# A change to a kernel

A Trainium2 kernel in raw Bass. Each change is traced through the code before it is run; then its result is given, and at the end why.

## The inputs

From the reference program:

~~~python
kernel_name = 'mk_seq_preln_d1_jaxref_r4_537309'
_drawn_inputs = setup_inputs
def setup_inputs(seed: int=0):
    np.random.seed(seed)
    _w = jnp.asarray
    def _L0_attn_setup():
        import jax, jax.numpy as jnp
        import numpy as np
        B, T, E, H = (2, 512, 256, 16)
        D = E // H
        key = jax.random.key(seed)
        k = jax.random.split(key, 6)
        return {'x': jax.random.normal(k[0], (B, T, E), dtype=jnp.float32), 'w_att_val': jax.random.normal(k[1], (H, D, D), dtype=jnp.float32) * (6.0 / D) ** 0.5, 'wv_w': jax.random.normal(k[2], (E, E), dtype=jnp.float32) * E ** (-0.5), 'wv_b': jnp.zeros((E,), dtype=jnp.float32), 'out_w': jax.random.normal(k[3], (E, E), dtype=jnp.float32) * E ** (-0.5), 'out_b': jnp.zeros((E,), dtype=jnp.float32)}
    _L0_attn_in = _L0_attn_setup()
    def _L0_ffn_setup():
        import jax, jax.numpy as jnp
        import numpy as np
        BLOCK = 16
        _GRID = jnp.array([0.0, 0.5, 1.0, 1.5, 2.0, 3.0, 4.0, 6.0], dtype=jnp.float32)
        _MID = jnp.array([0.25, 0.75, 1.25, 1.75, 2.5, 3.5, 5.0], dtype=jnp.float32)
        def fp4_quant_dequant(x):
            shape = x.shape
            xb = x.reshape(shape[:-1] + (shape[-1] // BLOCK, BLOCK))
            scale = jnp.max(jnp.abs(xb), axis=-1, keepdims=True) / 6.0
            scale = jnp.maximum(scale, jnp.float32(1e-12))
            xn = xb / scale
            idx = jnp.searchsorted(_MID, jnp.abs(xn))
            q = _GRID[idx] * jnp.sign(xn) * scale
            return q.reshape(shape)
        def fp4_linear(x, w):
            xq = fp4_quant_dequant(x)
            wq = fp4_quant_dequant(w)
            return jnp.einsum('bsk,nk->bsn', xq, wq)
        key = jax.random.key(seed)
        k1, k2, k3, k4 = jax.random.split(key, 4)
        H, I = (256, 704)
        x = jax.random.normal(k1, (4, 1024, H), dtype=jnp.float32)
        w_gate = jax.random.normal(k2, (I, H), dtype=jnp.float32) * 0.02
        w_up = jax.random.normal(k3, (I, H), dtype=jnp.float32) * 0.02
        w_down = jax.random.normal(k4, (H, I), dtype=jnp.float32) * 0.02
        return {'x': x, 'w_gate': w_gate, 'w_up': w_up, 'w_down': w_down}
    _L0_ffn_in = _L0_ffn_setup()
    _d = {'L0_attn_x': _L0_attn_in['x'], 'L0_attn_w_att_val': _L0_attn_in['w_att_val'], 'L0_attn_wv_w': _L0_attn_in['wv_w'], 'L0_attn_wv_b': _L0_attn_in['wv_b'], 'L0_attn_out_w': _L0_attn_in['out_w'], 'L0_attn_out_b': _L0_attn_in['out_b'], 'L0_ffn_w_gate': _L0_ffn_in['w_gate'], 'L0_ffn_w_up': _L0_ffn_in['w_up'], 'L0_ffn_w_down': _L0_ffn_in['w_down']}
    _x0 = _d['L0_attn_x']
    _d['L0_attn_x'] = jax.random.normal(jax.random.fold_in(jax.random.key(seed), 1), (16, 512, 256), dtype=_x0.dtype)
    del _x0
    return _d
def setup_inputs(seed=0):
    import zlib
    import numpy as np
    out = dict(_drawn_inputs(seed))
    spreads = {'L0_attn_wv_b': (0.0, 0.1), 'L0_attn_out_b': (0.0, 0.1)}
    factors = {}
    for name, (base, spread) in spreads.items():
        noise = np.random.default_rng([zlib.crc32(name.encode()), seed]).standard_normal(out[name].shape)
        drawn = base * np.exp(spread * noise) if base else spread * noise
        out[name] = jnp.asarray(drawn.astype(out[name].dtype))
    for name, factor in factors.items():
        out[name] = (out[name] * factor).astype(out[name].dtype)
    return out
~~~

## The kernel

This version passes the check below. Parts that the changes do not touch are left out, as marked.

~~~python
import concourse.bass as bass
from concourse import mybir
from contextlib import ExitStack
F32 = mybir.dt.float32
F32R = mybir.dt.float32r
U32 = mybir.dt.uint32
I32 = mybir.dt.int32
ALU = mybir.AluOpType
ACT = mybir.ActivationFunctionType
AX = mybir.AxisListType
P = 128
B, T, E = 16, 512, 256
H, D = 16, 16
I = 704
TT = T // P
TILES = B * TT
HALVES = E // P
HH = H // HALVES
QUAD = 4
QUADS = H // QUAD
BLK = 16
VW = 32
KM = 96
KS = KM + 2
# ... lines 25 to 37 left out
def fp4_quantize(dve, src, out, work, magnitude, scale, inverse, step, done):
# ... lines 39 to 41 left out
    dve.tensor_reduce(scale, f, AX.X, ALU.max, apply_absolute_value=True).then_inc(step, 1)
# ... lines 43 to 53 left out
    dve.tensor_scalar(magnitude.bitcast(I32), magnitude.bitcast(I32), float(ROUND_ADD), float(ROUND_MIN),
                      ALU.add, ALU.max).then_inc(step, 1)
    dve.wait_ge(step, done + 6)
    dve.tensor_tensor(work, work, magnitude, ALU.add).then_inc(step, 1)
    dve.wait_ge(step, done + 7)
    dve.tensor_tensor(work, work, magnitude, ALU.subtract).then_inc(step, 1)
    dve.wait_ge(step, done + 8)
# ... lines 61 to 72 stand in the diff
        def sb(name, shape, dt=F32, ctx=whole):
            return ctx.enter_context(nc.sbuf_tensor(name, shape, dt))
        x_all = sb("x_all", [P, TILES, E])
        ident = sb("ident", [P, P])
# ... lines 77 to 80 left out
        minus_half = sb("minus_half", [P, TT])
        eps = sb("eps", [P, TT])
        with ExitStack() as prep:
            tiles = dict(
# ... lines 85 to 88 left out
                v_bias=sb("v_bias", [P, E], F32, prep),
# ... lines 90 to 99 left out
def weights_block(nc, ctx, x, w_att, wv_w, wv_b, out_w, out_b, w_gate, w_up, w_down,
                  x_all, ident, minus_half, eps, gate_up_T, down_T, out_T, out_bias,
                  qw_high, qw_low, vw_high, vw_low, v_bias):
    def sb(name, shape, dt=F32):
        return ctx.enter_context(nc.sbuf_tensor(name, shape, dt))
    def sem(name):
        return ctx.enter_context(nc.semaphore(name))
    NGU = 2 * I // P
# ... lines 108 to 117 left out
    scale = sb("scale", [P, NGU * E // BLK])
# ... lines 119 to 121 left out
        sem(n) for n in ("x_loaded", "gu_loaded", "dn_loaded", "vw_loaded", "ow_loaded",
                         "qw_loaded", "bias_loaded"))
    consts, qw_zero, ident_made = sem("consts"), sem("qw_zero"), sem("ident_made")
# ... lines 125 to 138 left out
        for k, (at, width) in enumerate(FK):
            turns.append((dn[:, n, at:at + width], down_T[0:width, k, n * P:(n + 1) * P], 2 * FP4_STEPS, None))
    with nc.Block() as block:
# ... lines 142 to 185 left out
        def _(pe):
            pe.wait_ge(ident_made, 1)
            for n, (src, dst, steps, other) in enumerate(turns):
# ... lines 189 to 194 left out
                rows = dst.shape[0]
# ... lines 196 to 224 left out
def prepare_block(nc, ctx, x_all, ident, minus_half, eps, x_split, q_split, values,
                  qw_high, qw_low, vw_high, vw_low, v_bias):
    def sb(name, shape, dt=F32):
        return ctx.enter_context(nc.sbuf_tensor(name, shape, dt))
    def sem(name):
        return ctx.enter_context(nc.semaphore(name))
    def pair(name, shape, dt=F32):
        return [sb(f"{name}{u}", shape, dt) for u in range(2)]
    stats = pair("stats", [P, TT, 6])
    mean_var = pair("mean_var", [P, TT, 2])
    rstd = pair("rstd", [P, TT])
# ... lines 236 to 405 stand in the diff
    def pb(name, shape):
        return ctx.enter_context(nc.psum_tensor(name, shape, F32))
    def sem(name):
# ... lines 409 to 414 stand in the diff
    o_rows = sb("o_rows", [P, TT, E])
    o_T = [sb(f"o_T{a}", [P, T]) for a in range(HALVES)]
    neg_max = [sb(f"neg_max{u}", [P, QUAD * TT]) for u in range(2)]
    max_cols = [sb(f"max_cols{u}", [P, 2 * QUAD * TT]) for u in range(2)]
    max_turned = [sb(f"max_turned{u}", [P, 2 * QUAD * TT]) for u in range(2)]
    recip = sb("recip", [P, TT, QUAD])
    scores = [pb(f"scores{u}", [P, 2, T]) for u in range(2)]
    max_bank = [pb(f"max_bank{u}", [P, T]) for u in range(2)]
    pv = pb("pv", [P, T])
    misc = pb("misc", [P, T])
    stack_loaded = [sem(f"stack_loaded{g}") for g in range(QUADS)]
# ... lines 426 to 432 stand in the diff
        sem(n) for n in ("s_ready", "p_ready", "pv_done", "pv_saved"))
    misc_ready, misc_used, recip_done = sem("misc_ready"), sem("misc_used"), sem("recip_done")
    LAST = B * QUADS - 1
    def use(kind, b):
        if isinstance(b, int) and b == 0:
            return {"rows0": 0, "rows1": 1, "rows2": 2}[kind]
# ... lines 439 to 461 stand in the diff
                a, h0 = g * QUAD // HH, g * QUAD % HH
                for k in range(4):
                    src = q_split[bass.ds(b, 1), a, k // 2, :, h0:h0 + QUAD, :]
                    sp.dma_start(q_stack[g][D * k:D * k + D, :, :].bitcast(F32), src.rearrange("o d h t -> (o d) h t"))\
                      .then_inc(stack_loaded[g], 16)
                for k in range(2):
                    src = x_split[bass.ds(b, 1), a, :, :, h0:h0 + QUAD, :]
# ... lines 469 to 477 stand in the diff
                    sp.dma_start(max_rows[bass.ds(i, 1), :, r, :].rearrange("o c t -> (o c) t"),
                                 max_turned[g % 2][32 * r:32 * r + 32, :]).then_inc(max_stored, 16)
                sp.wait_ge(max_stored, 16 * TT * (i + 1))
                sp.dma_start(q_stack[g][96:KS, :, :].bitcast(F32),
                             max_rows[bass.ds(i, 1)].rearrange("o (l h s) r t -> (o l) h (s r t)", l=2, h=QUAD))\
                  .then_inc(max_loaded[g], 16)
            def quad(b, g, last):
                i = QUADS * b + g
                if not last:
                    sp.wait_ge(s_ready, 8 * i + 8)
                    load_stacks(b + 1, g)
# ... lines 489 to 495 stand in the diff
                load_values(0, g)
            load_maxima(0, 0, 0)
# ... lines 498 to 504 left out
        def _(pe):
            def max_scores(i, b, g, h, tiles, start):
                if h == 0 and tiles[0] == 0:
                    pe.wait_ge(stack_loaded[g], STACK * (b + 1))
                for s in tiles:
                    k = QUAD * TT * i + TT * h + s
                    if not (start and h == 0 and s < 2):
                        pe.wait_ge(m_used, k - 1)
                    pe.matmul(max_bank[s % 2][:, :], q_stack[g][0:KM, h, s * P:(s + 1) * P],
                              x_stack[g][0:KM, h, :], start=True, stop=True).then_inc(m_ready, 1)
            def key_scores(i, g, j, u, start):
                if not (start and j == 0):
                    pe.wait_ge(p_ready, 8 * i + 2 * j + u - 1)
                for k in range(2):
                    h = 2 * u + k
                    m = pe.matmul(scores[u][:, k, :], x_stack[g][0:KS, h, j * P:(j + 1) * P],
                                  q_stack[g][0:KS, h, :], start=True, stop=True)
                m.then_inc(s_ready, 1)
# ... lines 523 to 529 stand in the diff
                    m = pe.matmul(pv[VW * h:VW * h + VW, :], v[g][:, j, h, :], probs[j][:, h, :],
                                  start=(j == 0), stop=(j == TT - 1))
                m.then_inc(pv_done, 1)
            def other(kind, b):
                k = use(kind, b)
                if not (isinstance(k, int) and k == 0):
                    pe.wait_ge(misc_used, k)
                if kind[:4] == "rows":
                    g = int(kind[4])
                    pe.wait_ge(pv_saved, QUADS * (b - (g == 3)) + g + 1)
                    for s in range(TT):
                        m = pe.transpose(misc[:, s * P:(s + 1) * P], pv_rows[g % 2][:, s * P:(s + 1) * P],
                                         ident[:, :])
                elif kind[:4] == "turn":
                    a = int(kind[4])
                    for s in range(TT):
                        m = pe.transpose(misc[:, s * P:(s + 1) * P], o_rows[:, s, a * P:(a + 1) * P],
                                         ident[:, :])
                else:
                    for s in range(2):
                        t = 2 * int(kind[4]) + s
                        for a in range(HALVES):
                            m = pe.matmul(misc[:, s * E:(s + 1) * E], o_T[a][:, t * P:(t + 1) * P],
                                          out_T[:, a, :], start=(a == 0), stop=(a == HALVES - 1))
                m.then_inc(misc_ready, 1)
            def quad(b, g, first, last):
                i = QUADS * b + g
                start = first and g == 0
# ... lines 558 to 580 stand in the diff
                for g in range(QUADS):
                    quad(b, g, False, False)
            for g in range(QUADS):
                quad(B - 1, g, False, True)
            weigh_values(LAST, B - 1, QUADS - 1, TT - 1, False)
            for kind in ("rows3", "turn0", "turn1", "proj0", "proj1"):
# ... lines 587 to 594 stand in the diff
                    act.activation(probs[j][:, 2 * u:2 * u + 2, :], scores[u][:, :, :], ACT.Exp)\
                       .then_inc(p_ready, 1)
            def save(i, g, start):
                act.wait_ge(pv_done, TT * i + TT)
                act.activation(pv_rows[g % 2][:, :], pv[:, :], ACT.Copy).then_inc(pv_saved, 1)
            def turn(kind, b):
                act.wait_ge(misc_ready, use(kind, b) + 1)
                act.activation(o_T[int(kind[4])][:, :], misc[:, :], ACT.Copy).then_inc(misc_used, 1)
# ... lines 603 to 614 stand in the diff
                for g in range(QUADS):
                    quad(b, g, False)
            save(LAST, QUADS - 1, False)
            turn("turn0", B)
# ... lines 619 to 671 stand in the diff
                for g in range(QUADS):
                    quad(b, g, False, False)
# ... lines 674 to 680 stand in the diff
    def pb(name, shape):
        return ctx.enter_context(nc.psum_tensor(name, shape, F32))
    def sem(name):
        return ctx.enter_context(nc.semaphore(name))
    def pair(name, shape, dt=F32):
        return [sb(f"{name}{u}", shape, dt) for u in range(2)]
    stats, mean_var, rstd = pair("f_stats", [P, 6]), pair("f_mean_var", [P, 2]), pair("f_rstd", [P, 1])
    xn, xq, x_T = pair("f_xn", [P, E]), pair("f_xq", [P, E]), pair("f_x_T", [P, HALVES, P])
# ... lines 689 to 698 left out
    f_bn, f_mv, f_base, f_rstd, f_xn = (sem(n) for n in ("f_bn", "f_mv", "f_base", "f_rstd", "f_xn"))
    x_step, x_mag_done, x_quantized = sem("x_step"), sem("x_mag_done"), sem("x_quantized")
    h_step, h_mag_done, h_quantized = sem("h_step"), sem("h_mag_done"), sem("h_quantized")
    x_turned, x_moved, gu_made, gate_done, h_made, h_turned, h_moved, y_made, y_added = (
        sem(n) for n in ("f_x_turned", "f_x_moved", "gu_made", "gate_done", "h_made", "h_turned",
# ... lines 704 to 724 stand in the diff
            def deviation(n, u):
                pool.wait_ge(f_mv, n + 1)
                wait(pool, f_xn, n - 1)
# ... lines 728 to 732 left out
            def scale_back(n, level, scale, out, step, freed, freed_by, done):
                pool.wait_ge(step, S * (n + 1))
                wait(pool, freed, freed_by)
                pool.tensor_tensor(blocks(out), blocks(level), spread(scale, BLK), ALU.mult).then_inc(done, 1)
            def body(n, u):
                if exists(n):
                    scale_back(n, h_level[u][:, :], h_scale[u][:, :], hq[u][:, :], h_step,
                               h_turned, 2 * (n - 1), h_quantized)
                if exists(n + 3):
                    scale_back(n + 3, x_level[1 - u][:, :], x_scale[1 - u][:, :], xq[1 - u][:, :], x_step,
# ... lines 743 to 749 stand in the diff
                wait(dve, freed, n - 1)
                dve.tensor_reduce(scale, blocks(src), AX.X, ALU.max, apply_absolute_value=True)\
                   .then_inc(step, 1)
            def scale_of(n, scale, step):
                dve.wait_ge(step, S * n + 1)
                dve.tensor_scalar(scale, scale, 1.0 / 6.0, SCALE_MIN, ALU.mult, ALU.max).then_inc(step, 1)
# ... lines 756 to 771 left out
            def body(n, u):
# ... lines 773 to 810 left out
                if exists(n - 2):
                    dve.wait_ge(y_made, n - 1)
                    at = x_all[:, bass.ds(n - 2, 1), :].rearrange("p o e -> p (o e)")
# ... lines 814 to 823 left out
                    unshift(m, xs[3], xs[4], x_step)
                if has_stats:
# ... lines 826 to 832 stand in the diff
                act.wait_ge(step, S * n + 4)
                act.activation(mag, units, ACT.Abs, scale=2.0 ** 22).then_inc(done, 1)
            def body(n, u):
                if exists(n + 2):
                    act.wait_ge(x_turned, n + 3)
                    act.activation(x_T[u][:, :, :], x_bank[:, :, :], ACT.Copy).then_inc(x_moved, 1)
# ... lines 839 to 848 left out
                if exists(n - 1):
                    for k in range(2):
# ... lines 851 to 853 left out
                        a = act.activation(h_T[1 - u][:, 4 * k:4 * k + full, :], h_bank[k][:, 0:full, :],
                                           ACT.Copy)
                        a.then_inc(h_moved, 1)
                        if full < len(slices):
# ... lines 858 to 864 stand in the diff
            def turn_x(n, u):
                pe.wait_ge(x_quantized, n + 1)
                wait(pe, x_moved, n)
                for a in range(HALVES):
                    m = pe.transpose(x_bank[:, a, :], xq[u][:, a * P:(a + 1) * P], ident[:, :])
                m.then_inc(x_turned, 1)
# ... lines 871 to 896 left out
            def body(n, u):
                if exists(n + 2):
                    turn_x(n + 2, u)
                if exists(n - 1):
                    turn_h(n - 1, 1 - u)
                if exists(n + 1):
# ... lines 903 to 909 stand in the diff
            with sp.Fori(0, TILES) as n:
                sp.wait_ge(y_added, n + 1)
                sp.dma_start(rows[:, bass.ds(n, 1), :], x_all[:, bass.ds(n, 1), :]).then_inc(stored, 16)
            sp.wait_ge(stored, 16 * TILES)
# ... lines 914 to 934 left out
~~~

## The check

Each version is built for the chip and then run in the instruction-level simulator with its race detector on. The run must end, and the outputs must be finite and agree with the reference within bounds. A version can fail by a data race, a semaphore race, a deadlock, NaN or inf, wrong values, a read of memory that it has not written, or a refusal by the build. The simulator fills memory that was never written with NaN and refuses most reads of bytes that still belong to an earlier tile. The race detector takes semaphore waits and drains, with what follows from them, as order. Queue order serves between TensorE's matmuls and transposes, except in the row-tile case below; on another engine it does not order a compute instruction's write after an earlier compute instruction's read, whatever the distance. It also counts as data races, when nothing orders them, two engines on one PSUM bank and 32-partition quadrant, reads included; two matmuls from different row tiles of one tiling mode into one bank and quadrant; and two Pool instructions in which different Q7 cores both read or both write the same 16 partitions, the cores being counted from each operand's start partition. A wait on an engine's compute instruction covers its earlier compute instructions. Most reads of SBUF or PSUM bytes last written under another tensor's name are refused, padding included.

## Change 1, to the kernel above

~~~diff
--- before.py
+++ after.py
@@ -61,12 +61,23 @@
     dve.tensor_tensor(blocks(out), blocks(work), spread(scale, BLK), ALU.mult).then_inc(step, 1)
     return done + 9
 FP4_STEPS = 9
+def wait(eng, semaphore, count):
+    if not (isinstance(count, int) and count <= 0):
+        eng.wait_ge(semaphore, count)
+def rounds(eng, body, first, loop, last):
+    for n in range(first, 2 * loop[0]):
+        body(n, n % 2)
+    with eng.Fori(*loop) as b:
+        for u in range(2):
+            body(2 * b + u, u)
+    for n in range(2 * loop[1], last):
+        body(n, n % 2)
 def build(nc, x, w_att, wv_w, wv_b, out_w, out_b, w_gate, w_up, w_down, out):
     def dram(name, shape, dt):
         return nc.dram_tensor(name, shape, dt, kind="Internal").ap()
     x_split = dram("x_split", [B, HALVES, 2, D, HH, T], F32)
     q_split = dram("q_split", [B, HALVES, 2, D, HH, T], F32)
-    values = dram("values", [B, TT, P, H * VW], F32)
+    values = dram("values", [B, TT, P, E], F32)
     max_rows = dram("max_rows", [B * QUADS, 2 * QUAD * TT, TT, 32], F32)
     whole = ExitStack()
     with whole:
@@ -236,170 +247,163 @@
     xn = pair("xn", [P, TT, E])
     xh, xl = pair("xh", [P, HALVES, T], F32R), pair("xl", [P, HALVES, T], F32R)
     qh, ql = pair("qh", [P, HALVES, T], F32R), pair("ql", [P, HALVES, T], F32R)
-    v = pair("v", [P, TT, H, VW])
+    v = pair("v", [P, TT, E])
     turn_bank = [[ctx.enter_context(nc.psum_tensor(f"xt{u}{a}", [P, T], F32)) for a in range(HALVES)]
                  for u in range(2)]
     q_bank = [ctx.enter_context(nc.psum_tensor(f"qb{a}", [P, T], F32)) for a in range(HALVES)]
     v_bank = [ctx.enter_context(nc.psum_tensor(f"vb{a}", [P, E], F32)) for a in range(2)]
-    consts, bn_done, mv_done, rstd_base, rstd_done = (
-        sem(n) for n in ("p_consts", "bn_done", "mv_done", "rstd_base", "rstd_done"))
+    bn_done, mv_done, rstd_base, rstd_done = (
+        sem(n) for n in ("bn_done", "mv_done", "rstd_base", "rstd_done"))
     xn_done, x_turned, xh_done, xl_done = (sem(n) for n in ("xn_done", "x_turned", "xh_done", "xl_done"))
     q_made, qh_done, ql_done, v_made, v_done = (
         sem(n) for n in ("q_made", "qh_done", "ql_done", "v_made", "v_done"))
-    stored = [sem(f"stored{u}") for u in range(2)]
-    STORES = 5 * 16
+    x_stored = [sem(f"x_stored{u}") for u in range(2)]
+    q_stored = [sem(f"q_stored{u}") for u in range(2)]
+    v_stored = [sem(f"v_stored{u}") for u in range(2)]
+    ROUNDS = (-3, (1, B // 2 - 2), B)
+    def exists(n):
+        return not isinstance(n, int) or 0 <= n < B
+    def stored(n, u, per_batch):
+        return (n - u) * (per_batch * 8) + per_batch * 16
     with nc.Block() as block:
         @block.gpsimd
         def _(pool):
-            for u in range(2):
-                pool.memset(v[u][:, :, :, D:VW], 0.0).then_inc(consts, 1)
-            for u in range(2):
-                pool.wait_ge(consts, 2)
-                pool.memset(v[u][:, :, :, D:D + 1], 1.0).then_inc(consts, 1)
-            def batch(n, u):
-                pool.wait_ge(mv_done, TT * n + TT)
-                pool.tensor_tensor(rstd[u][:, :], mean_var[u][:, :, 1], eps[:, :], ALU.add)\
-                    .then_inc(rstd_base, 1)
-                pool.wait_ge(rstd_base, n + 1)
-                pool.tensor_tensor(rstd[u][:, :], rstd[u][:, :], minus_half[:, :], ALU.pow)\
-                    .then_inc(rstd_done, 1)
-            with pool.Fori(0, B // 2) as b:
-                for u in range(2):
-                    batch(2 * b + u, u)
+            def body(n, u):
+                m, w = n + 3, 1 - u
+                if exists(m):
+                    pool.wait_ge(mv_done, TT * m + TT)
+                    wait(pool, xn_done, TT * (m - 1))
+                    pool.tensor_tensor(rstd[w][:, :], mean_var[w][:, :, 1], eps[:, :], ALU.add)\
+                        .then_inc(rstd_base, 1)
+                    pool.wait_ge(rstd_base, m + 1)
+                    pool.tensor_tensor(rstd[w][:, :], rstd[w][:, :], minus_half[:, :], ALU.pow)\
+                        .then_inc(rstd_done, 1)
+            rounds(pool, body, *ROUNDS)
         @block.vector
         def _(dve):
-            def statistics(n, u):
-                for s in range(TT):
-                    dve.bn_stats(stats[u][:, s, :], x_all[:, bass.ds(n * TT + s, 1), :]).then_inc(bn_done, 1)
-            def mean_variance(u):
-                for s in range(TT):
-                    dve.bn_aggr(mean_var[u][:, s, :], stats[u][:, s, :]).then_inc(mv_done, 1)
-            def normalize(n, u, first):
+            def low_x(n, u):
+                wait(dve, x_stored[u], stored(n - 2, u, 2) if not isinstance(n, int) or n >= 2 else 0)
+                for a in range(HALVES):
+                    dve.wait_ge(xh_done, HALVES * n + a + 1)
+                    dve.tensor_tensor(xl[u][:, a, :], turn_bank[u][a][:, :],
+                                      xh[u][:, a, :].bitcast(F32), ALU.subtract).then_inc(xl_done, 1)
+            def normalize(n, u):
                 dve.wait_ge(rstd_done, n + 1)
-                if not first:
-                    dve.wait_ge(x_turned, HALVES * (n - 1))
+                wait(dve, x_turned, HALVES * (n - 1))
                 for s in range(TT):
                     dve.tensor_scalar(xn[u][:, s, :].rearrange("p (a d h) -> p a d h", d=D, h=HH),
                                       x_all[:, bass.ds(n * TT + s, 1), :]
                                       .rearrange("p o (a h d) -> p (o a) d h", d=D, h=HH),
                                       mean_var[u][:, s, 0:1], rstd[u][:, s:s + 1],
                                       ALU.subtract, ALU.mult).then_inc(xn_done, 1)
-            def low_x(n, u, first, last):
-                if not last:
-                    dve.wait_ge(bn_done, TT * (n + 2))
-                if not first:
-                    dve.wait_ge(stored[u], stores_of(n - 2, u))
-                for a in range(HALVES):
-                    dve.wait_ge(xh_done, HALVES * n + a + 1)
-                    dve.tensor_tensor(xl[u][:, a, :], turn_bank[u][a][:, :],
-                                      xh[u][:, a, :].bitcast(F32), ALU.subtract).then_inc(xl_done, 1)
-            def low_q_and_values(n, u):
+            def statistics(n, u):
+                wait(dve, mv_done, TT * (n - 1))
+                for s in range(TT):
+                    dve.bn_stats(stats[u][:, s, :], x_all[:, bass.ds(n * TT + s, 1), :]).then_inc(bn_done, 1)
+            def low_q(n, u):
+                wait(dve, q_stored[u], stored(n - 2, u, 2) if not isinstance(n, int) or n >= 2 else 0)
                 for a in range(HALVES):
                     dve.wait_ge(qh_done, HALVES * n + a + 1)
                     dve.scalar_tensor_tensor(out=ql[u][:, a, :], in0=q_bank[a][:, :], scalar=D ** -0.5,
                                              in1=qh[u][:, a, :].bitcast(F32), op0=ALU.mult,
                                              op1=ALU.subtract).then_inc(ql_done, 1)
+            def take_values(n, u):
+                wait(dve, v_stored[u], stored(n - 2, u, 1) if not isinstance(n, int) or n >= 2 else 0)
                 for s in range(TT):
                     dve.wait_ge(v_made, TT * n + s + 1)
-                    dve.tensor_tensor(v[u][:, s, :, 0:D],
-                                      v_bank[s % 2][:, :].rearrange("p (h d) -> p h d", d=D),
-                                      v_bias[:, :].rearrange("p (h d) -> p h d", d=D),
-                                      ALU.add).then_inc(v_done, 1)
-            def stores_of(n, u):
-                return (n - u) * (STORES // 2) + STORES
-            def batch(n, u, start, last):
-                first = start
-                normalize(n, u, first)
-                if not (start and u == 0):
-                    low_q_and_values(n - 1, 1 - u)
-                if not last:
-                    statistics(n + 1, 1 - u)
-                low_x(n, u, first, last)
-                if not last:
+                    dve.tensor_tensor(v[u][:, s, :], v_bank[s % 2][:, :], v_bias[:, :], ALU.add)\
+                       .then_inc(v_done, 1)
+            def mean_variance(u):
+                for s in range(TT):
+                    dve.bn_aggr(mean_var[u][:, s, :], stats[u][:, s, :]).then_inc(mv_done, 1)
+            def body(n, u):
+                if exists(n + 3):
+                    statistics(n + 3, 1 - u)
+                if exists(n + 1):
+                    low_x(n + 1, 1 - u)
+                if exists(n + 2):
+                    if exists(n + 3):
+                        dve.wait_ge(bn_done, TT * (n + 4))
+                    normalize(n + 2, u)
+                if exists(n + 3):
+                    if not exists(n + 2):
+                        dve.wait_ge(bn_done, TT * (n + 4))
                     mean_variance(1 - u)
-            statistics(0, 0)
-            dve.wait_ge(consts, 4)
-            dve.wait_ge(bn_done, TT)
-            mean_variance(0)
-            batch(0, 0, True, False)
-            batch(1, 1, True, False)
-            with dve.Fori(1, B // 2 - 1) as b:
-                for u in range(2):
-                    batch(2 * b + u, u, False, False)
-            batch(B - 2, 0, False, False)
-            batch(B - 1, 1, False, True)
-            low_q_and_values(B - 1, 1)
+                if exists(n):
+                    low_q(n, u)
+                    take_values(n, u)
+            rounds(dve, body, *ROUNDS)
         @block.scalar
         def _(act):
-            def batch(n, u, first):
-                if not first:
-                    act.wait_ge(stored[u], (n - 2 - u) * (STORES // 2) + STORES)
-                for a in range(HALVES):
-                    act.wait_ge(x_turned, HALVES * n + a + 1)
-                    act.activation(xh[u][:, a, :], turn_bank[u][a][:, :], ACT.Copy).then_inc(xh_done, 1)
-                for a in range(HALVES):
-                    act.wait_ge(q_made, HALVES * n + a + 1)
-                    act.activation(qh[u][:, a, :], q_bank[a][:, :], ACT.Copy, scale=D ** -0.5)\
-                       .then_inc(qh_done, 1)
-            batch(0, 0, True)
-            batch(1, 1, True)
-            with act.Fori(1, B // 2) as b:
-                for u in range(2):
-                    batch(2 * b + u, u, False)
+            def body(n, u):
+                if exists(n + 1):
+                    wait(act, x_stored[1 - u], stored(n - 1, 1 - u, 2) if not isinstance(n, int) or n >= 1 else 0)
+                    for a in range(HALVES):
+                        act.wait_ge(x_turned, HALVES * (n + 1) + a + 1)
+                        act.activation(xh[1 - u][:, a, :], turn_bank[1 - u][a][:, :], ACT.Copy).then_inc(xh_done, 1)
+                if exists(n):
+                    wait(act, q_stored[u], stored(n - 2, u, 2) if not isinstance(n, int) or n >= 2 else 0)
+                    for a in range(HALVES):
+                        act.wait_ge(q_made, HALVES * n + a + 1)
+                        act.activation(qh[u][:, a, :], q_bank[a][:, :], ACT.Copy, scale=D ** -0.5)\
+                           .then_inc(qh_done, 1)
+            rounds(act, body, *ROUNDS)
         @block.tensor
         def _(pe):
-            def batch(n, u, start):
-                if not start:
-                    pe.wait_ge(xl_done, HALVES * (n - 1))
+            def turn(n, u):
+                wait(pe, xl_done, HALVES * (n - 1))
                 for a in range(HALVES):
                     for s in range(TT):
                         if a == 0:
                             pe.wait_ge(xn_done, TT * n + s + 1)
                         t = pe.transpose(turn_bank[u][a][:, s * P:(s + 1) * P],
-                                         xn[u][:, s, a * P:(a + 1) * P],
-                                         ident[:, :])
+                                         xn[u][:, s, a * P:(a + 1) * P], ident[:, :])
                     t.then_inc(x_turned, 1)
+            def products(n, u):
                 for a in range(HALVES):
                     pe.wait_ge(xl_done, HALVES * n + a + 1)
-                    if not (start and u == 0):
-                        pe.wait_ge(ql_done, HALVES * n + a + 1 - HALVES)
+                    wait(pe, ql_done, HALVES * (n - 1) + a + 1)
                     terms = [(qw_low, xl), (qw_low, xh), (qw_high, xl), (qw_high, xh)]
                     for k, (w, xs) in enumerate(terms):
                         m = pe.matmul(q_bank[a][:, :], w[:, a, :], xs[u][:, a, :],
                                       start=(k == 0), stop=(k == len(terms) - 1))
                     m.then_inc(q_made, 1)
                 for s in range(TT):
-                    if not (start and u == 0 and s < 2):
-                        pe.wait_ge(v_done, TT * n + s - 1)
+                    wait(pe, v_done, TT * n + s - 1)
                     terms = [(xs, w, a) for xs, w in ((xl, vw_low), (xl, vw_high), (xh, vw_low), (xh, vw_high))
                              for a in range(HALVES)]
                     for k, (xs, w, a) in enumerate(terms):
                         m = pe.matmul(v_bank[s % 2][:, :], xs[u][:, a, s * P:(s + 1) * P], w[:, a, :],
                                       start=(k == 0), stop=(k == len(terms) - 1))
                     m.then_inc(v_made, 1)
-            batch(0, 0, True)
-            batch(1, 1, True)
-            with pe.Fori(1, B // 2) as b:
-                for u in range(2):
-                    batch(2 * b + u, u, False)
+            def body(n, u):
+                if exists(n + 1):
+                    turn(n + 1, 1 - u)
+                if exists(n):
+                    products(n, u)
+            rounds(pe, body, *ROUNDS)
         @block.sync
         def _(sp):
             def rows(t, n, hl):
                 return t[bass.ds(n, 1), :, hl].rearrange("o a d h t -> (d h) (o a) t")
-            with sp.Fori(0, B // 2) as b:
-                for u in range(2):
-                    n = 2 * b + u
-                    sp.wait_ge(xl_done, HALVES * n + HALVES)
-                    sp.dma_start(rows(x_split, n, 0), xh[u][:, :, :].bitcast(F32)).then_inc(stored[u], 16)
-                    sp.dma_start(rows(x_split, n, 1), xl[u][:, :, :].bitcast(F32)).then_inc(stored[u], 16)
+            def body(n, u):
+                if exists(n + 1):
+                    m, w = n + 1, 1 - u
+                    sp.wait_ge(xl_done, HALVES * m + HALVES)
+                    sp.dma_start(rows(x_split, m, 0), xh[w][:, :, :].bitcast(F32)).then_inc(x_stored[w], 16)
+                    sp.dma_start(rows(x_split, m, 1), xl[w][:, :, :].bitcast(F32)).then_inc(x_stored[w], 16)
+                if exists(n):
                     sp.wait_ge(ql_done, HALVES * n + HALVES)
-                    sp.dma_start(rows(q_split, n, 0), qh[u][:, :, :].bitcast(F32)).then_inc(stored[u], 16)
-                    sp.dma_start(rows(q_split, n, 1), ql[u][:, :, :].bitcast(F32)).then_inc(stored[u], 16)
+                    sp.dma_start(rows(q_split, n, 0), qh[u][:, :, :].bitcast(F32)).then_inc(q_stored[u], 16)
+                    sp.dma_start(rows(q_split, n, 1), ql[u][:, :, :].bitcast(F32)).then_inc(q_stored[u], 16)
                     sp.wait_ge(v_done, TT * n + TT)
-                    sp.dma_start(values[bass.ds(n, 1)].rearrange("o s p c -> p (o s) c"),
-                                 v[u][:, :, :, :].rearrange("p s h c -> p s (h c)")).then_inc(stored[u], 16)
+                    sp.dma_start(values[bass.ds(n, 1)].rearrange("o s p c -> p (o s) c"), v[u][:, :, :])\
+                      .then_inc(v_stored[u], 16)
+            rounds(sp, body, *ROUNDS)
             for u in range(2):
-                sp.wait_ge(stored[u], STORES * (B // 2))
+                sp.wait_ge(x_stored[u], 32 * (B // 2))
+                sp.wait_ge(q_stored[u], 32 * (B // 2))
+                sp.wait_ge(v_stored[u], 16 * (B // 2))
 def attention_block(nc, ctx, x_all, ident, out_T, out_bias, x_split, q_split, values, max_rows):
     def sb(name, shape, dt=F32):
         return ctx.enter_context(nc.sbuf_tensor(name, shape, dt))
@@ -409,6 +413,7 @@
         return ctx.enter_context(nc.semaphore(name))
     q_stack = [sb(f"q_stack{g}", [P, QUAD, T], F32R) for g in range(QUADS)]
     x_stack = [sb(f"x_stack{g}", [P, QUAD, T], F32R) for g in range(QUADS)]
+    v_dense = [sb(f"v_dense{g}", [P, TT, QUAD * D]) for g in range(QUADS)]
     v = [sb(f"v_quad{g}", [P, TT, QUAD, VW]) for g in range(QUADS)]
     probs = [sb(f"probs{j}", [P, QUAD, T]) for j in range(TT)]
     pv_rows = [sb(f"pv_rows{u}", [P, T]) for u in range(2)]
@@ -426,7 +431,8 @@
     max_loaded = [sem(f"max_loaded{g}") for g in range(QUADS)]
     v_loaded = [sem(f"v_loaded{g}") for g in range(QUADS)]
     STACK = 6 * 16
-    consts, bias_added, max_stored = sem("a_consts"), sem("bias_added"), sem("max_stored")
+    zeros_set, ones_set, v_spread = sem("zeros_set"), sem("ones_set"), sem("v_spread")
+    bias_added, max_stored = sem("bias_added"), sem("max_stored")
     m_ready, m_used, m_split, m_low, m_turned = (
         sem(n) for n in ("m_ready", "m_used", "m_split", "m_low", "m_turned"))
     s_ready, p_ready, pv_done, pv_saved = (
@@ -439,23 +445,38 @@
         if isinstance(b, int) and b == B:
             order = ("rows3", "turn0", "turn1", "proj0", "proj1")
         else:
-            order = ("rows3", "turn0", "turn1", "rows0", "proj0", "proj1", "rows1", "rows2")
+            order = ("rows3", "turn0", "turn1", "proj0", "rows0", "proj1", "rows1", "rows2")
         return 8 * b - 5 + order.index(kind)
-    AFTER = {(0, 2): "rows3", (0, 3): "turn0", (1, 0): "turn1", (1, 2): "rows0",
-             (1, 3): "proj0", (2, 0): "proj1", (2, 2): "rows1", (3, 2): "rows2"}
+    IN_STEP = {(0, 2): "rows3", (0, 3): "turn0", (1, 0): "turn1", (1, 1): "proj0",
+               (1, 2): "rows0", (1, 3): "proj1", (2, 2): "rows1", (3, 2): "rows2"}
     def stands(kind, first):
         return kind is not None and not (first and kind in ("rows3", "turn0", "turn1", "proj0", "proj1"))
     with nc.Block() as block:
         @block.gpsimd
         def _(pool):
             for g in range(QUADS):
-                for t in (q_stack[g], x_stack[g]):
-                    pool.memset(t[64:96, :, :].bitcast(F32), 0.0).then_inc(consts, 1)
-                pool.memset(x_stack[g][96:KS, :, :].bitcast(F32), 1.0).then_inc(consts, 1)
-            pool.wait_ge(consts, 3 * QUADS)
-            with pool.Fori(0, TILES) as n:
-                at = x_all[:, bass.ds(n, 1), :].rearrange("p o e -> p (o e)")
+                pool.memset(x_stack[g][96:KS, :, :].bitcast(F32), 1.0).then_inc(ones_set, 1)
+            pool.wait_ge(ones_set, QUADS)
+            for g in range(QUADS):
+                pool.memset(v[g][:, :, :, D:VW], 0.0).then_inc(ones_set, 1)
+            pool.wait_ge(ones_set, 2 * QUADS)
+            for g in range(QUADS):
+                pool.memset(v[g][:, :, :, D:D + 1], 1.0).then_inc(ones_set, 1)
+            pool.wait_ge(ones_set, 3 * QUADS)
+            def quad(b, g, first):
+                i = QUADS * b + g
+                pool.wait_ge(v_loaded[g], 16 * (b + 1))
+                if not first:
+                    pool.wait_ge(pv_done, TT * (i - QUADS) + TT)
+                at = x_all[:, bass.ds(i, 1), :].rearrange("p o e -> p (o e)")
                 pool.tensor_tensor(at, at, out_bias[:, :], ALU.add).then_inc(bias_added, 1)
+                pool.tensor_copy(v[g][:, :, :, 0:D], v_dense[g][:, :, :].rearrange("p s (h d) -> p s h d", d=D))\
+                    .then_inc(v_spread, 1)
+            for g in range(QUADS):
+                quad(0, g, True)
+            with pool.Fori(1, B) as b:
+                for g in range(QUADS):
+                    quad(b, g, False)
         @block.sync
         def _(sp):
             def load_stacks(b, g):
@@ -469,9 +490,8 @@
                     sp.dma_start(x_stack[g][2 * D * k:2 * D * k + 2 * D, :, :].bitcast(F32),
                                  src.rearrange("o l d h t -> (o l d) h t")).then_inc(stack_loaded[g], 16)
             def load_values(b, g):
-                src = values[bass.ds(b, 1), :, :, g * QUAD * VW:(g + 1) * QUAD * VW]
-                sp.dma_start(v[g][:, :, :, :].rearrange("p s h c -> p s (h c)"),
-                             src.rearrange("o s p c -> p (o s) c")).then_inc(v_loaded[g], 16)
+                src = values[bass.ds(b, 1), :, :, g * QUAD * D:(g + 1) * QUAD * D]
+                sp.dma_start(v_dense[g][:, :, :], src.rearrange("o s p c -> p (o s) c")).then_inc(v_loaded[g], 16)
             def load_maxima(i, b, g):
                 sp.wait_ge(m_turned, i + 1)
                 for r in range(TT):
@@ -489,7 +509,7 @@
                 if not (last and g >= 2):
                     load_maxima(i + 2, b + (g + 2) // QUADS, (g + 2) % QUADS)
                 if not last:
-                    sp.wait_ge(pv_done, TT * i + TT)
+                    sp.wait_ge(v_spread, i + 1)
                     load_values(b + 1, g)
             for g in range(QUADS):
                 load_stacks(0, g)
@@ -523,7 +543,7 @@
             def weigh_values(i, b, g, j, start):
                 pe.wait_ge(p_ready, 8 * i + 2 * j + 2)
                 if j == 0:
-                    pe.wait_ge(v_loaded[g], 16 * (b + 1))
+                    pe.wait_ge(v_spread, i + 1)
                     if not start:
                         pe.wait_ge(pv_saved, i)
                 for h in range(QUAD):
@@ -558,23 +578,29 @@
                 ahead = not (last and g >= 2)
                 ab, ag = b + (g + 2) // QUADS, (g + 2) % QUADS
                 for j in range(TT):
+                    kind = IN_STEP.get((g, j))
+                    if stands(kind, first):
+                        other(kind, b)
                     if j == 0:
                         pe.wait_ge(max_loaded[g], 16 * (b + 1))
                     for u in range(2):
+                        if ahead:
+                            max_scores(i + 2, ab, ag, j, (u,), False)
                         key_scores(i, g, j, u, start)
-                        if ahead:
-                            max_scores(i + 2, ab, ag, j, (2 * u, 2 * u + 1), False)
+                    if ahead:
+                        max_scores(i + 2, ab, ag, j, (2,), False)
                     if j > 0:
                         weigh_values(i, b, g, j - 1, start)
                     elif not start:
                         weigh_values(i - 1, b - (g == 0), (g - 1) % QUADS, TT - 1, False)
-                    kind = AFTER.get((g, j))
-                    if stands(kind, first):
-                        other(kind, b)
-            pe.wait_ge(consts, 12)
+                    if ahead:
+                        max_scores(i + 2, ab, ag, j, (3,), False)
             for g in range(2):
+                pe.wait_ge(zeros_set, 2 * g + 2)
                 for h in range(QUAD):
                     max_scores(g, 0, g, h, range(TT), g == 0)
+            pe.wait_ge(zeros_set, 2 * QUADS)
+            pe.wait_ge(ones_set, 3 * QUADS)
             for g in range(QUADS):
                 quad(0, g, True, False)
             with pe.Fori(1, B - 1) as b:
@@ -587,8 +613,8 @@
                 other(kind, B)
         @block.scalar
         def _(act):
-            def exponentials(i, j, start):
-                for u in range(2):
+            def exponentials(i, j, start, units=range(2)):
+                for u in units:
                     act.wait_ge(s_ready, 8 * i + 2 * j + u + 1)
                     if not start and u == 0:
                         act.wait_ge(pv_done, TT * (i - 1) + j + 1)
@@ -603,12 +629,13 @@
             def quad(b, g, first):
                 i = QUADS * b + g
                 for j in range(TT):
-                    exponentials(i, j, first and g == 0)
+                    exponentials(i, j, first and g == 0, (0,))
+                    kind = IN_STEP.get((g, j))
+                    if stands(kind, first) and kind[:4] == "turn":
+                        turn(kind, b)
+                    exponentials(i, j, first and g == 0, (1,))
                     if j == 0 and not (first and g == 0):
                         save(i - 1, (g - 1) % QUADS, first)
-                    kind = AFTER.get((g, j))
-                    if stands(kind, first) and kind[:4] == "turn":
-                        turn(kind, b)
             for g in range(QUADS):
                 quad(0, g, True)
             with act.Fori(1, B) as b:
@@ -619,53 +646,70 @@
             turn("turn1", B)
         @block.vector
         def _(dve):
-            def reduce_max(i, g, h):
-                for s in range(TT):
-                    dve.wait_ge(m_ready, QUAD * TT * i + TT * h + s + 1)
-                    dve.tensor_reduce(neg_max[g % 2][:, TT * h + s:TT * h + s + 1], max_bank[s % 2][:, :],
-                                      AX.X, ALU.max, negate=True).then_inc(m_used, 1)
-            def turn_max(i, g, start):
+            def reduce_max(i, g, h, s):
+                dve.wait_ge(m_ready, QUAD * TT * i + TT * h + s + 1)
+                dve.tensor_reduce(neg_max[g % 2][:, TT * h + s:TT * h + s + 1], max_bank[s % 2][:, :],
+                                  AX.X, ALU.max, negate=True).then_inc(m_used, 1)
+            def max_part(part, i, g, start):
                 u, n = g % 2, QUAD * TT
-                dve.wait_ge(m_used, n * (i + 1))
-                dve.tensor_copy(max_cols[u][:, 0:n].bitcast(F32R), neg_max[u][:, :]).then_inc(m_split, 1)
-                dve.wait_ge(m_split, i + 1)
-                dve.tensor_tensor(max_cols[u][:, n:2 * n].bitcast(F32R), neg_max[u][:, :],
-                                  max_cols[u][:, 0:n], ALU.subtract).then_inc(m_low, 1)
-                dve.wait_ge(m_low, i + 1)
-                if not start:
-                    dve.wait_ge(max_stored, 16 * TT * (i - 1))
-                dve.transpose(max_turned[u][:, :], max_cols[u][:, :]).then_inc(m_turned, 1)
-            def other(kind, b):
+                if part == 0:
+                    dve.wait_ge(m_used, n * (i + 1))
+                    if not start:
+                        dve.wait_ge(m_turned, i - 1)
+                    dve.tensor_copy(max_cols[u][:, 0:n].bitcast(F32R), neg_max[u][:, :]).then_inc(m_split, 1)
+                elif part == 1:
+                    dve.wait_ge(m_split, i + 1)
+                    dve.tensor_tensor(max_cols[u][:, n:2 * n].bitcast(F32R), neg_max[u][:, :],
+                                      max_cols[u][:, 0:n], ALU.subtract).then_inc(m_low, 1)
+                else:
+                    dve.wait_ge(m_low, i + 1)
+                    if not start:
+                        dve.wait_ge(max_stored, 16 * TT * (i - 1))
+                    dve.transpose(max_turned[u][:, :], max_cols[u][:, :]).then_inc(m_turned, 1)
+            def other(part, kind, b):
                 k = use(kind, b)
-                dve.wait_ge(misc_ready, k + 1)
                 if kind[:4] == "rows":
                     g = int(kind[4])
                     rows = misc[:, :].rearrange("p (s h c) -> p s h c", h=QUAD, c=VW)
-                    dve.reciprocal(recip[:, :, :], rows[:, :, :, D]).then_inc(recip_done, 1)
-                    dve.wait_ge(recip_done, QUADS * (b - (g == 3)) + g + 1)
-                    dst = o_rows[:, :, g * QUAD * D:(g + 1) * QUAD * D].rearrange("p s (h d) -> p s h d", d=D)
-                    dve.tensor_tensor(dst, rows[:, :, :, 0:D],
-                                      recip[:, :, :].unsqueeze(3).broadcast_to([P, TT, QUAD, D]),
-                                      ALU.mult).then_inc(misc_used, 1)
-                else:
+                    if part == 0:
+                        dve.wait_ge(misc_ready, k + 1)
+                        dve.reciprocal(recip[:, :, :], rows[:, :, :, D]).then_inc(recip_done, 1)
+                    else:
+                        dve.wait_ge(recip_done, QUADS * (b - (g == 3)) + g + 1)
+                        dst = o_rows[:, :, g * QUAD * D:(g + 1) * QUAD * D]\
+                            .rearrange("p s (h d) -> p s h d", d=D)
+                        dve.tensor_tensor(dst, rows[:, :, :, 0:D],
+                                          recip[:, :, :].unsqueeze(3).broadcast_to([P, TT, QUAD, D]),
+                                          ALU.mult).then_inc(misc_used, 1)
+                elif part == 0:
+                    dve.wait_ge(misc_ready, k + 1)
+                    dve.wait_ge(bias_added, TT * b)
                     at = x_all[:, bass.ds(TT * (b - 1) + 2 * int(kind[4]), 2), :]
                     dve.tensor_tensor(at, misc[:, :].rearrange("p (s e) -> p s e", e=E), at, ALU.add)\
                        .then_inc(misc_used, 1)
             def quad(b, g, first, last):
                 i = QUADS * b + g
+                ahead = not (last and g >= 2)
+                turning = not (last and g == 3)
                 for j in range(TT):
-                    if not (last and g >= 2):
-                        reduce_max(i + 2, g, j)
-                    kind = AFTER.get((g, j))
-                    if stands(kind, first) and kind[:4] != "turn":
-                        other(kind, b)
-                if not (last and g >= 2):
-                    turn_max(i + 2, g, False)
+                    kind = IN_STEP.get((g, j))
+                    for s in range(TT):
+                        if ahead:
+                            reduce_max(i + 2, g, j, s)
+                        if j == 0 and s < 3 and turning:
+                            max_part(s, i + 1, (g + 1) % QUADS, first and g == 0)
+                        if s < 2 and stands(kind, first) and kind[:4] != "turn":
+                            other(s, kind, b)
+            for g in range(QUADS):
+                for t in (q_stack[g], x_stack[g]):
+                    dve.memset(t[64:96, :, :].bitcast(F32), 0.0).then_inc(zeros_set, 1)
             for g in range(2):
                 for h in range(QUAD):
-                    reduce_max(g, g, h)
-                turn_max(g, g, True)
-            dve.wait_ge(bias_added, TILES)
+                    for s in range(TT):
+                        reduce_max(g, g, h, s)
+                if g == 0:
+                    for part in range(3):
+                        max_part(part, g, g, True)
             for g in range(QUADS):
                 quad(0, g, True, False)
             with dve.Fori(1, B - 1) as b:
@@ -674,7 +718,8 @@
             for g in range(QUADS):
                 quad(B - 1, g, False, True)
             for kind in ("rows3", "proj0", "proj1"):
-                other(kind, B)
+                for part in range(2):
+                    other(part, kind, B)
 def ffn_block(nc, ctx, x_all, ident, minus_half, eps, gate_up_T, down_T, out):
     def sb(name, shape, dt=F32):
         return ctx.enter_context(nc.sbuf_tensor(name, shape, dt))
@@ -704,21 +749,9 @@
                          "h_moved", "y_made", "y_added"))
     stored = sem("y_stored")
     S = 6
-    FIRST, LAST = -4, TILES + 2
-    LOOP = (1, TILES // 2 - 2)
-    def rounds(eng, body):
-        for n in range(FIRST, 2 * LOOP[0]):
-            body(n, n % 2)
-        with eng.Fori(*LOOP) as b:
-            for u in range(2):
-                body(2 * b + u, u)
-        for n in range(2 * LOOP[1], LAST):
-            body(n, n % 2)
+    ROUNDS = (-4, (1, TILES // 2 - 2), TILES + 2)
     def exists(n):
         return not isinstance(n, int) or 0 <= n < TILES
-    def wait(eng, semaphore, count):
-        if not (isinstance(count, int) and count <= 0):
-            eng.wait_ge(semaphore, count)
     with nc.Block() as block:
         @block.gpsimd
         def _(pool):
@@ -743,7 +776,7 @@
                                x_turned, n + 2, x_quantized)
                 if exists(n + 4):
                     deviation(n + 4, u)
-            rounds(pool, body)
+            rounds(pool, body, *ROUNDS)
         @block.vector
         def _(dve):
             def amax(n, src, scale, step, freed):
@@ -826,7 +859,7 @@
                     if not (has_x or has_h):
                         dve.wait_ge(f_bn, n + 5)
                     dve.bn_aggr(mean_var[u][:, :], stats[u][:, :]).then_inc(f_mv, 1)
-            rounds(dve, body)
+            rounds(dve, body, *ROUNDS)
         @block.scalar
         def _(act):
             def magnitude(n, units, mag, step, done):
@@ -858,7 +891,7 @@
                             w = slices[-1][1]
                             act.activation(h_T[1 - u][0:w, 4 * k + full, :], h_bank[k][0:w, full, :],
                                            ACT.Copy).then_inc(h_moved, 1)
-            rounds(act, body)
+            rounds(act, body, *ROUNDS)
         MOVES = 3
         @block.tensor
         def _(pe):
@@ -903,7 +936,7 @@
                     gate_up(n + 1, 1 - u)
                 if exists(n - 1):
                     down(n - 1, 1 - u)
-            rounds(pe, body)
+            rounds(pe, body, *ROUNDS)
         @block.sync
         def _(sp):
             rows = out.rearrange("b (s p) e -> p (b s) e", p=P)
~~~

### Trace

1. Hunks in order.
- `wait`, `rounds` become module helpers; `values` shrinks to [B, TT, P, E].
- prepare_block: `v` is dense [P, TT, E]; `consts` goes; `stored` splits into `x_stored`, `q_stored`, `v_stored`; all five engines are pipelined with ROUNDS = (-3, (1, 6), 16).
- attention_block: new `v_dense[g]`, `zeros_set`, `ones_set`, `v_spread`; new `use` order and `IN_STEP`.
- Pool: memsets on `x_stack`, `v[g]`; per quad a bias add on `x_all` and a copy `v_dense` → `v[g]`.
- SP: `load_values` fills `v_dense`, waits `v_spread`.
- PE, ACT, DVE quads reordered; `max_part`, two-part `other`; zero memsets move to DVE.
- ffn_block: shared `rounds`, same numbers.

2. Prepare ranges. n = -3..1 static, loop n = 2..11, static 12..15. In the loop n+3 ≤ 14 exists; n-2-u is even, so `stored` = 32 per batch pair for x and q, 16 for v. Slot u holds 8 batches: 256 and 128 match the final waits.

3. Prepare DVE, slot reuse. Is `stats[1-u]` for m = n+3 rewritten over the `bn_aggr` read of m-2? `wait(dve, mv_done, TT * (n - 1))` means batches 0..m-2 aggregated; closed. `bn_aggr` reads after `bn_done ≥ TT*(n+4)` in both branches (n = -3 waits 4). `mean_var[1-u]` for m is written over the read by `normalize(m-2)` one body earlier. In body n, `low_x(n+1)` waits `xh_done` of batch n+1, which follows `x_turned`, which follows `xn_done` ≥ TT(n+1)+4, that is `normalize(n+1)` = m-2. At n = 12, m = 15, `low_x(13)` exists, so the chain holds to the end. Pool's read of `mean_var` for m-2 is covered by `rstd_done` in `normalize(m-2)`. Pool's `rstd[w]` write waits `xn_done ≥ TT*(m-1)`, covering `normalize(m-2)`.

4. Prepare deadlock? PE body n: `turn(n+1)` needs `normalize(n+1)` (DVE body n-1) and `xl_done ≥ 2n`. DVE body n: `low_x(n+1)` needs ACT `xh(n+1)`, first in ACT body n, needing `turn(n+1)`. `products(n)` needs `low_q(n-1)` from DVE body n-1 and `v_done` from DVE body n, which waits only `v_made` of earlier s. No cycle. `q_bank[a]`: ACT read, then DVE after `qh_done`, then PE after `ql_done`. `qh[u]` rewrite waits `q_stored`, whose DMA waited `ql_done`. `xh[1-u]` for n+1 is written over PE's reads in `products(n-1)`: ACT waits `x_turned` of `turn(n+1)`, a later PE instruction, which covers them.

5. `misc` order. PE `other` waits `misc_used ≥ k`, k = 8b-5+index. b = 0: rows0..2 are 0..2; b = 1: rows3 = 3 ... rows2 = 10. `IN_STEP` issue order (0,2),(0,3),(1,0),(1,1),(1,2),(1,3),(2,2),(3,2) equals `order`. Each increment depends on the previous use, so ACT and DVE increments form one chain. `other` now precedes the step: rows3 at (0,2) needs `save(i-1)`, in ACT j = 0, needing `weigh_values(i-1, ..., TT-1)` in PE j = 0; earlier. ACT `turn` sits between exp u=0 and u=1; PE `key_scores(u=1)` needs only step j-1's exp. DVE `other` follows `reduce_max` s=0, whose matmul PE issues right after its `other`. Rows0 rewriting `o_rows` follows turn0 and turn1 through `misc_used`. No cycle.

6. `max_bank` order. PE issues tiles 0,1,2,3 per h in order with `m_used ≥ k-1`; the count k is unchanged. `max_part` for i+1 runs in quad i at j = 0; `m_used ≥ 16(i+2)` was reached in quad i-1. Call count: quad 0 in the prologue, quads 1..63 in quads 0..62. SP `load_maxima(i+2)` in SP quad i waits `m_turned ≥ i+3`, from DVE quad i+1 j = 0, needing `max_scores(i+3)` and stacks loaded in SP quad i-1; PE's wait `max_loaded` for i+1 comes from SP quad i-1 too. PE quad i+1 j = 0 waits `max_loaded` for i+1, needing `m_turned ≥ i+2`, DVE quad i. Live.

7. `neg_max` reuse. `reduce_max(i+2, g, 0, 0)` writes `neg_max[g%2]` column 0; part 1 of `max_part(i)` read it in quad i-1, and part 2 there waits `m_low ≥ i+1` on DVE. Closed. `max_cols` rewrite waits `m_turned ≥ (i+1)-1`. `max_stored ≥ 64(i-1)` for quad i: the next store group needs `m_turned ≥ i`, and each group is issued after SP waited the previous total. The threshold 64(i-1) can only be crossed by group i-2, since group i-1 is issued after SP's own wait for 64(i-1).

8. `recip`: part 0 of the next rows writes it after `misc_ready`, which follows `misc_used` of the earlier multiply. Ordered.

9. Pool memsets. `v[g]` columns D:VW zero, wait, then column D ones; the copy writes 0:D after `ones_set ≥ 12`. All `v[g]` operands start at partition 0. `x_stack[g][96:KS]` memset: PE waits `ones_set ≥ 12` before `key_scores`. Zero rows 64:96: prologue `max_scores` waits `zeros_set ≥ 2g+2`. The stack DMAs write partitions 0..63, disjoint.

10. `v_dense`/`v[g]`. Copy i waits `v_loaded[g] ≥ 16(b+1)` and `pv_done ≥ TT(i-4)+TT`, the last read of `v[g]`. SP reloads `v_dense[g]` after `v_spread ≥ i+1`; one DMA in flight per semaphore. `pv_done` for quad i-4 j=3 arrives in PE quad i-3, before quad i needs `v_spread`. Growth: 4 × 1 KiB per partition.

11. Bias add. Tile i of `x_all`, i = 4b+g, covers 0..63 = TILES. proj for batch b-1 reads tiles 4(b-1)..4b-1 and waits `bias_added ≥ 4b`; at b = B it waits 64. Pool adds tile i ≥ 4b concurrently, different bytes. In the Fori loop the offsets are dynamic via `bass.ds`, one tile each. Consecutive Pool add and copy use operands starting at partition 0, so the same core serves the same partitions; no cross-core pair. `out_bias` is only read.

12. ACT `save(i-1)` writes `pv_rows[(g-1)%2]`, read by PE's rows transpose of quad i-3. That transpose is issued at step j=2 of quad i-2; `save` waits `pv_done` from PE quad i j=0, later on PE. `o_T[a]` rewrite in `turn` waits `misc_ready` of a later PE use than the previous proj. `probs[j]` heads 2..3 follow the u=0 wait on `pv_done`.

13. `pv` bank: `weigh_values` j=0 waits `pv_saved ≥ i`, issued at PE step j=1; save(i-1) is in ACT step 0 after both exps. Live. The first `weigh_values` of quad 0 skips the wait, as nothing earlier read `pv`.

14. Legality. DVE memset on 32 partitions from 64 in SBUF; Pool copy SBUF to SBUF; `take_values` has one PSUM input. `values` columns g*64..g*64+63 equal heads 4g..4g+3 of 16 d, matching `(h d)`.

15. Weighing. No certain fault came out of the traced lines; the prologue SP lines 498–504 are left out. The riskiest new accesses are the `mean_var` rewrite, closed through `low_x`'s `xh_done` wait, and the Pool copy into `v[g]`, closed by `pool.wait_ge(pv_done, TT * (i - QUADS) + TT)`. The forecast is a pass, with a residual chance of a race in so large a reorder.

Verdict before the run: it passes the check (chance of passing: 66 in 100).

### Result

The version passed the check.

## Why change 1 passed

A near version failed with a data race:

~~~text
RaceCondition: Serialization hazard (Pool instruction with Q7 core 0 writing SBUF partitions 96-111 then Pool instruction with Q7 core 6 writing SBUF partitions 96-111): the earlier instruction is Pool instruction #49 and engine Pool is only synchronized with Pool instructions through #45 when the current instruction issues; two Q7 cores both reading, or both writing, the same 16 SBUF partitions at the same time can corrupt data and hang the Pool engine (seen on trn2 hardware). Make the Pool engine wait for the earlier instruction's completion before it issues the current one.
Earlier instruction:
[cut]
~~~

From that version to this one:

~~~diff
--- before.py
+++ after.py
@@ -457,4 +457,5 @@
             for g in range(QUADS):
                 pool.memset(x_stack[g][96:KS, :, :].bitcast(F32), 1.0).then_inc(ones_set, 1)
+            pool.wait_ge(ones_set, QUADS)
             for g in range(QUADS):
                 pool.memset(v[g][:, :, :, D:VW], 0.0).then_inc(ones_set, 1)
@@ -468,8 +469,8 @@
                 if not first:
                     pool.wait_ge(pv_done, TT * (i - QUADS) + TT)
+                at = x_all[:, bass.ds(i, 1), :].rearrange("p o e -> p (o e)")
+                pool.tensor_tensor(at, at, out_bias[:, :], ALU.add).then_inc(bias_added, 1)
                 pool.tensor_copy(v[g][:, :, :, 0:D], v_dense[g][:, :, :].rearrange("p s (h d) -> p s h d", d=D))\
                     .then_inc(v_spread, 1)
-                at = x_all[:, bass.ds(i, 1), :].rearrange("p o e -> p (o e)")
-                pool.tensor_tensor(at, at, out_bias[:, :], ALU.add).then_inc(bias_added, 1)
             for g in range(QUADS):
                 quad(0, g, True)
~~~

The most fragile place is the opening of the new Pool block in `attention_block`. The rule, stated by the message and the check: two Pool instructions in which different Q7 cores both write the same 16 partitions need a wait or an explicit drain between them, with cores counted from the operand's start partition.

`pool.memset(x_stack[g][96:KS, :, :]...)` starts at partition 96, so core 0 serves the group 96-111. The next memset, `pool.memset(v[g][:, :, :, D:VW], 0.0)`, starts at partition 0, where 6 × 16 = 96 gives that group to core 6. Writing to different tensors does not help. The Trainium skill's "GPSIMD Engine Reference" adds that each core starts the next Pool instruction once its own share is done.

`pool.wait_ge(ones_set, QUADS)` closes this: `ones_set` reaches 4 only when all four `x_stack` memsets have completed. The near version lacked that line, and its message names core 0, then core 6, on 96-111. The other difference, the order of the bias add and the copy in Pool's `quad`, does not bear on this fault: every operand of both starts at partition 0. The four instructions after #45, ending at #49, are likely those memsets, and the later instruction is likely the first `v[g]` memset.

In the kernel before the change, `pool.wait_ge(consts, 3 * QUADS)` separated the same memset from the full-partition bias add. The hazard is real on trn2; this version on a chip: not run.

The trace in hindsight. The forecast was right, but the line that the near version's run shows to be decisive was never tested. Step 9 noted that `v[g]` starts at partition 0 and checked the `x_stack[g][96:KS]` memset against PE alone. It did not pair the two memsets or quote `pool.wait_ge(ones_set, QUADS)`, so step 15 ranked other accesses as riskiest. Steps 3, 7 and 10 closed real reuse risks, and their counts hold.

Step 4 is false in "waits only `v_made` of earlier s": `take_values` also waits on `v_stored[u]`, for (n-2-u)·8+16 from n = 2. No cycle results.

Step 6 leaned on the left-out SP lines 498–504, a gap that step 15 noted. The pass settles that doubt and the residual race, for the simulator.

To carry over. When a change places Pool compute instructions with different start partitions next to each other, count the Q7 cores from each operand's start partition. Where two different cores both write, or both read, the same 16 partitions, look for a Pool wait on the earlier instruction's completion or an explicit drain, even if the tensors differ.
